# A change to a kernel

A Trainium2 kernel in raw Bass. Each change is traced through the code before it is run; then its result is given, and at the end why.

## The inputs

From the reference program:

~~~python
kernel_name = 'mk_flamingo_gated_d1_seqx_r4_8085e8'
~~~

The reference program's inputs, by name, type and shape:

~~~text
x: float32 [32, 100, 512]
ctx_1024: float32 [32, 361, 256]
g_xattn: float32 [1]
g_ffn: float32 [1]
L0_xattn_Wq: float32 [512, 2048]
L0_xattn_Wk: float32 [256, 2048]
L0_xattn_Wv: float32 [256, 2048]
L0_xattn_Wo: float32 [2048, 512]
L0_xattn_gq: float32 [128]
L0_xattn_gk: float32 [128]
L0_ffn_w_gate: float32 [2048, 512]
L0_ffn_w_up: float32 [2048, 512]
L0_ffn_w_down: float32 [512, 2048]
~~~

## The kernel

This version passes the check below. Parts that the changes do not touch are left out, as marked.

~~~python
import concourse.bass as bass
from concourse import mybir
from contextlib import ExitStack
F32 = mybir.dt.float32
BF16 = mybir.dt.bfloat16
ALU = mybir.AluOpType
ACT = mybir.ActivationFunctionType
AX_X = mybir.AxisListType.X
EPS = 1e-5
ROUND = 1.5 * 2.0 ** 23
QMAX = 127.0
def started(value):
    return not isinstance(value, int) or value > 0
def product(pe, out, w_hi, w_lo, m_hi, m_lo, first, last):
    pe.matmul(out, w_hi, m_hi, start=first, stop=False)
    pe.matmul(out, w_hi, m_lo, start=False, stop=False)
    return pe.matmul(out, w_lo, m_hi, start=False, stop=last)
def attention_block(nc, x, ctx, g_xattn, wq, wk, wv, wo, gq, gk, x1):
    B, SQ, DM = x.shape
    _, SK, DC = ctx.shape
    D = gq.shape[0]
    INNER = wq.shape[1]
    H = INNER // D
    P = 128
    PAIRS = B // 2
    QT = 2 * SQ
    G = 4
    NG = H // G
    UNITS = 2 * NG
    CM = DM // P
    CC = DC // P
    KVT = -(-SK // P)
    KV = [min(P, SK - t * P) for t in range(KVT)]
    SKP = SK + SK % 2
    SKF = KVT * P
    SQR = -(-SQ // 16) * 16
    NT = DM // P
    TWO = 2
    QD = G // TWO
    YB = NT // TWO
    PIECE = INNER // 2
# ... lines 42 to 73 left out
    def has_keys(u, last):
        return u + 2 < UNITS or not last
    def has_scores(u, last):
        return u + 1 < UNITS or not last
    def has_mixed(u, last):
        return u < UNITS or not last
    def more_queries(u, last):
        return u % 2 == 1 and ((u + 3) // 2 < NG or not last)
    AT_FIRST = {k: n for n, k in enumerate(shared_uses(True, False))}
    AT_LOOP = {k: n for n, k in enumerate(shared_uses(False, False))}
    AT_LAST = {k: n for n, k in enumerate(shared_uses(False, True))}
    USES = len(AT_LOOP)
    assert USES % 2 == 0
    def use(i, key):
        if isinstance(i, int) and i < 0:
            return AT_FIRST[key], AT_FIRST[key] % 2
        last = isinstance(i, int) and i == PAIRS - 1
        k = (AT_LAST if last else AT_LOOP)[key] + len(AT_FIRST)
        return i * USES + k, k % 2
    def unit(i, u):
        return i * UNITS + u
    def head(i, u, h):
        return i * (UNITS * G) + (u * G + h)
    def tile(i, u, t):
        return i * (UNITS * KVT) + (u * KVT + t)
    def keys_turned(i, u):
        return i * (UNITS // 2 * KVT * 16) + (u // 2 + 1) * (KVT * 16)
    def probs_turned(i, u):
        return i * (UNITS // 2 * 32) + (u // 2 + 1) * 32
    with ExitStack() as stack:
        def sb(name, shape, dt):
            return stack.enter_context(nc.sbuf_tensor(name, shape, dt))
        def sem(name):
            return stack.enter_context(nc.semaphore(name))
# ... lines 108 to 120 left out
        STAGES = len(slots)
# ... lines 122 to 126 left out
        ctxT_hi, ctxT_lo = sb("ctxT_hi", [P, 2, CC, SKP], BF16), sb("ctxT_lo", [P, 2, CC, SKP], BF16)
        xin = sb("xin", [SQ, 2, DM], F32)
        xT_hi, xT_lo = sb("xT_hi", [P, CM, QT], BF16), sb("xT_lo", [P, CM, QT], BF16)
        qT_hi, qT_lo = sb("qT_hi", [P, 2, G, QT], BF16), sb("qT_lo", [P, 2, G, QT], BF16)
# ... lines 131 to 133 left out
        yT = sb("yT", [P, NT, QT], F32)
        xres = sb("xres", [SQ, 2, DM], F32)
        ident, ones = sb("ident", [P, P], F32), sb("ones", [P, 2], F32)
        minus_half, zeros = sb("minus_half", [P, 2 * G], F32), sb("zeros", [P, P], BF16)
# ... lines 138 to 145 left out
        def bank(name):
            return stack.enter_context(nc.psum_tensor(name, [P, 512], F32))
# ... lines 148 to 157 left out
        x_in = [sem(f"x_in{b}") for b in range(2)]
        xres_in = [sem(f"xres_in{b}") for b in range(2)]
        x1_out = [sem(f"x1_out{b}") for b in range(2)]
        nat_hi_done, nat_ready = sem("nat_hi_done"), sem("nat_ready")
# ... lines 162 to 177 left out
        for w, hi, lo, n in ((wk, wk_hi, wk_lo, CC), (wq, wq_hi, wq_lo, CM), (wv, wv_hi, wv_lo, CC)):
# ... lines 179 to 181 left out
            if hi is wk_hi:
                WK_PIECES = len(pieces)
            if hi is wq_hi:
                WQ_PIECES = len(pieces)
        wo_heads = wo.rearrange("(h p) n -> p h n", p=P)
        PER = PIECE // DM
        for h in range(0, H, PER):
            pieces.append((wo_heads[:, h:h + PER, :], wo_hi[:, h:h + PER, :], wo_lo[:, h:h + PER, :]))
        def staged(n, like):
            s = slots[n % STAGES]
            return s if len(like.shape) == 2 else s.rearrange("p (h n) -> p h n", h=PER)
        block = stack.enter_context(nc.Block())
        @block.sync
        def _(sp):
# ... lines 196 to 198 left out
            def load_ctx(j, b):
                row = (j * 2 + b) * SK
                full = (KVT - 1) * P
                sp.dma_start(ctx_raw[:, b, 0:KVT - 1, :],
                             ctx_rows[bass.ds(row, full), :].rearrange("(t p) d -> p t d", p=P)
                             ).then_inc(ctx_in[b], 16)
                sp.dma_start(ctx_raw[0:KV[-1], b, KVT - 1, :],
                             ctx_rows[bass.ds(row + full, KV[-1]), :]).then_inc(ctx_in[b], 16)
            def load_x(j, b, dst, s):
                sp.dma_start(dst[:, b, :], x_rows[bass.ds((j * 2 + b) * SQ, SQ), :]).then_inc(s[b], 16)
            def store(i, b):
                sp.wait_ge(y_added, i * 2 + (b + 2))
                sp.dma_start(x1[bass.ds((i * 2 + b) * SQ, SQ), :], xres[:, b, :]).then_inc(x1_out[b], 16)
            def turn_keys(i, u, t):
                b, rows = u % 2, -(-KV[t] // 16) * 16
                sp.wait_ge(k_lo_done, tile(i, u, t) + 1)
                sp.sem_inc(sp_passed, 1)
                if t == 0 and started(unit(i, u) - 1):
                    sp.wait_ge(scored, head(i, u - 1, 0))
                    sp.sem_inc(sp_passed, 1)
                sp.dma_start_transpose(kT[:, b, :, :, t * P:t * P + rows].rearrange("p a h s -> p (a h) s"),
                                       ksplit[0:rows, t, :, :].rearrange("s a n -> s (a n)")).then_inc(kT_in[b], 16)
            def turn_probs(i, u, k):
                b = u % 2
                sp.wait_ge(p_lo_done, head(i, u, (k + 1) * TWO))
                sp.sem_inc(sp_passed, 1)
                sp.dma_start_transpose(pT[:, b, k, :, :, :, :].rearrange("p a h t q -> p (a h t) q"),
                                       psplit[:, k, :, :, :].rearrange("q a h s -> q (a h s)")
                                       ).then_inc(pT_in[b], 16)
            for b in range(2):
                load_ctx(0, b)
                load_x(0, b, xin, x_in)
            for n, (src, hi, lo) in enumerate(pieces):
                if n >= STAGES:
# ... lines 233 to 238 left out
            for b in range(2):
                load_x(0, b, xres, xres_in)
            turn_probs(-1, UNITS, 0), turn_probs(-1, UNITS, 1)
            turn_keys(-1, UNITS + 2, 0), turn_keys(-1, UNITS + 2, 1), turn_keys(-1, UNITS + 2, 2)
            turn_probs(-1, UNITS + 1, 0), turn_probs(-1, UNITS + 1, 1)
            def turn(i, u, last):
                if not last and u == 1:
                    for b in range(2):
                        sp.wait_ge(ctxT_hi_done, (i * 2 + b + 1) * CC)
                        sp.sem_inc(sp_passed, 1)
                        sp.wait_ge(nat_ready, (i * 2 + b + 1) * KVT)
                        sp.sem_inc(sp_passed, 1)
                        load_ctx(i + 1, b)
                        sp.wait_ge(xT_hi_done, i * 2 + b + 1)
                        load_x(i + 1, b, xin, x_in)
                if has_keys(u, last):
                    turn_keys(i, u + 2, 0), turn_keys(i, u + 2, 1), turn_keys(i, u + 2, 2)
                if has_scores(u, last):
                    turn_probs(i, u + 1, 0), turn_probs(i, u + 1, 1)
                if u == UNITS:
                    for b in range(2):
                        store(i, b)
                    if not last:
                        for b in range(2):
                            sp.wait_ge(x1_out[b], i * 16 + 16)
                            load_x(i + 1, b, xres, xres_in)
            with sp.Fori(0, PAIRS - 1) as i:
                for u in range(1, UNITS + 1):
                    turn(i, u, False)
            for u in range(1, UNITS + 1):
                turn(PAIRS - 1, u, True)
            for b in range(2):
                sp.wait_ge(x1_out[b], PAIRS * 16)
        @block.tensor
        def _(eng):
            pe = nc.tensor
            def shared_bank(i, key):
                n, k = use(i, key)
                if started(n - 1):
                    eng.wait_ge(shared_free, n - 1)
                return shared_ps[k]
            def keys(i, u, t):
                v = u % UNITS
                hg, b, n = v // 2, v % 2, tile(i, u, t)
                if t == 0 and v < 2:
                    first = isinstance(i, int) and i < 0
                    eng.wait_ge(shared_free, use(i if first or u >= UNITS else i - 1, ("ctx", b, CC - 1))[0] + 1)
                if started(n - 1):
# ... lines 287 to 293 left out
            def scores(i, u, h):
                v, n = u % UNITS, head(i, u, h)
                b, g = v % 2, v // 2 % 2
                if h == 0:
                    eng.wait_ge(kT_in[b], keys_turned(i, u))
                if started(n - 1):
                    eng.wait_ge(exp_done, n - 1)
                qs = slice(b * SQ, (b + 1) * SQ)
                product(pe, score_ps[h % 2][0:SQ, 0:SK], qT_hi[:, g, h, qs], qT_lo[:, g, h, qs],
                        kT[:, b, 0, h, 0:SK], kT[:, b, 1, h, 0:SK], True, True).then_inc(scored, 1)
            def mixed(i, u, c):
                v = u % UNITS
                b = v % 2
                ps = shared_bank(i, ("m", u, c))
                if c == 0:
                    eng.wait_ge(nat_ready, ((i + u // UNITS) * 2 + b + 1) * KVT)
                    eng.wait_ge(pT_in[b], probs_turned(i, u))
                for t in range(KVT):
                    cols, rows = slice(c * P, (c + 1) * P), slice(0, KV[t])
                    last = product(pe, ps[:, 0:G * SQ], nat_hi[rows, b, t, cols], nat_lo[rows, b, t, cols],
                                   pT[rows, b, :, 0, :, t, 0:SQ], pT[rows, b, :, 1, :, t, 0:SQ], t == 0, t == KVT - 1)
                last.then_inc(shared_done, 1)
            def turn_ctx(i, b, c):
                ps = shared_bank(i, ("ctx", b, c))
                if c == 0:
                    eng.wait_ge(ctx_in[b], (i + 2) * 32)
                for t in range(KVT):
                    last = pe.transpose(ps[:, t * P:t * P + KV[t]],
                                        ctx_raw[0:KV[t], b, t, c * P:(c + 1) * P], ident[0:KV[t], 0:KV[t]])
                last.then_inc(shared_done, 1)
            def turn_x(i, b):
                ps = shared_bank(i, ("x", b))
                eng.wait_ge(xhat_ready, (i + 1) * 2 + b + 1)
                for c in range(CM):
                    last = pe.transpose(ps[:, c * SQ:(c + 1) * SQ], xin[:, b, c * P:(c + 1) * P], ident[0:SQ, 0:SQ])
                last.then_inc(shared_done, 1)
            def queries(i, u, k):
                hg = (u + 3) // 2
                ps = shared_bank(i, ("q", u, k))
                if hg == NG and k == 0:
                    eng.wait_ge(shared_free, use(i, ("x", 1))[0] + 1)
                for j in range(TWO):
                    h = hg % NG * G + k * TWO + j
                    for c in range(CM):
                        last = product(pe, ps[:, j * QT:(j + 1) * QT], wq_hi[:, c, h * D:(h + 1) * D],
                                       wq_lo[:, c, h * D:(h + 1) * D], xT_hi[:, c, :], xT_lo[:, c, :],
                                       c == 0, c == CM - 1)
                last.then_inc(shared_done, 1)
            def query_squares(i, u):
                ps = shared_bank(i, ("qss", u))
                eng.wait_ge(q_sq_done, i * (NG * QD) + ((u + 3) // 2 + 1) * QD)
                for b in range(2):
                    for h in range(G):
                        last = pe.matmul(ps[0:SQ, b * G + h:b * G + h + 1], qsq[:, h, b * SQ:(b + 1) * SQ],
                                         ones[:, 0:1], start=True, stop=True)
                last.then_inc(shared_done, 1)
            def heads_out(i, u, k):
                hg = (u - 2) // 2
                ps = shared_bank(i, ("o", u, k))
                if k == 0:
                    eng.wait_ge(shared_free, use(i, ("m", u - 1, CC - 1))[0] + 1)
                for j in range(TWO):
                    h = k * TWO + j
                    cols = slice((hg * G + h) * D, (hg * G + h + 1) * D)
                    for c in range(CC):
                        last = product(pe, ps[:, j * QT:(j + 1) * QT], wv_hi[:, c, cols], wv_lo[:, c, cols],
                                       uT_hi[:, c, h, :], uT_lo[:, c, h, :], c == 0, c == CC - 1)
                last.then_inc(shared_done, 1)
            def project(i, u, m):
                hg = (u - 2) // 2
                out = y_ps[m // TWO][:, m % TWO * QT:(m % TWO + 1) * QT]
                if hg == 0 and m % TWO == 0:
                    eng.wait_ge(y_added, i * 2 + 1)
                    pe.matmul(y_ps[m // TWO][:, 0:TWO * QT], zeros[:, :], wk_hi[:, 0, 0:TWO * QT],
                              start=True, stop=False)
                for h in range(G):
                    if m == 0 and h % TWO == 0:
# ... lines 371 to 376 left out
            def turn_y(i, b):
                eng.wait_ge(y_free, (i + 1) * YB)
                for m in range(NT):
                    last = pe.transpose(y_ps[b][0:SQ, m * P:(m + 1) * P], yT[:, m, b * SQ:(b + 1) * SQ], ident[:, :])
                last.then_inc(y_turned, 1)
            def first_turn(i, u):
                keys(i, u + 2, 0), keys(i, u + 2, 1)
                scores(i, u + 1, 0), scores(i, u + 1, 1)
                keys(i, u + 2, 2)
                scores(i, u + 1, 2), scores(i, u + 1, 3)
                mixed(i, u, 0), mixed(i, u, 1)
            def two_turns(i, u, last):
                v = u + 1
                ku, su, qu = has_keys(u, last), has_scores(u, last), more_queries(u, last)
                kv, sv, mv = has_keys(v, last), has_scores(v, last), has_mixed(v, last)
                turn_b0 = turn_b1 = u == UNITS - 3 and not last
                new_x = u == UNITS - 5 and not last
                if ku:
                    keys(i, u + 2, 0), keys(i, u + 2, 1)
# ... lines 396 to 461 left out
            for u in range(1, UNITS, 2):
                two_turns(PAIRS - 1, u, True)
        @block.scalar
        def _(eng):
            act = nc.scalar
            def copy(out, in_):
                return act.activation(out, in_, ACT.Copy)
            def keys_square(i, u, t):
                eng.wait_ge(keys_done, tile(i, u, t) + 1)
                act.activation(ksq[0:KV[t], (u + t) % 2, :], keys_ps[(u + t) % 2][0:KV[t], :],
                               ACT.Square).then_inc(ksq_done, 1)
            def keys_hi(i, u, t):
                eng.wait_ge(khat_done, tile(i, u, t) + 1)
                if t == 0 and started(unit(i, u)):
                    eng.wait_ge(kT_in[1 - u % 2], keys_turned(i, u - 1))
                copy(ksplit[0:KV[t], t, 0, :], khat[0:KV[t], (u + t) % 2, :]).then_inc(k_hi_done, 1)
            def softmax_exp(i, u, h):
                v = u % UNITS
                b, r = v % 2, v % 2 * G + h
                eng.wait_ge(nbias_done, head(i, u, h) + 1)
                act.activation(prob[:, b, h, :], score_ps[h % 2][0:SQ, 0:SK], ACT.Exp, bias=nbias[:, b, h:h + 1],
                               scale=qrs[:, v // 2 % 2, r:r + 1], accum_out=den[:, b, h:h + 1]).then_inc(exp_done, 1)
            def probs_hi(i, u, h):
                b = u % 2
                if h == 0 and started(unit(i, u)):
                    eng.wait_ge(pT_in[1 - b], probs_turned(i, u - 1))
                eng.wait_ge(rden_done, head(i, u, h) + 1)
                act.activation(psplit[0:SQ, h // TWO, 0, h % TWO, 0:SK], prob[:, b, h, :], ACT.Copy,
                               scale=rden[:, b, h:h + 1]).then_inc(p_hi_done, 1)
            def mixed_hi(i, u, c):
                n, k = use(i, ("m", u, c))
                eng.wait_ge(shared_done, n + 1)
                copy(uT_hi[:, c, :, (u % 2) * SQ:(u % 2 + 1) * SQ],
                     shared_ps[k][:, 0:G * SQ].rearrange("p (h q) -> p h q", h=G)).then_inc(u_hi_done, 1)
            def turn_ctx_hi(i, b, c):
                n, k = use(i, ("ctx", b, c))
                eng.wait_ge(shared_done, n + 1)
                copy(ctxT_hi[:, b, c, 0:SK], shared_ps[k][:, 0:SK]).then_inc(ctxT_hi_done, 1)
            def turn_x_hi(i, b):
                n, k = use(i, ("x", b))
                eng.wait_ge(shared_done, n + 1)
                copy(xT_hi[:, :, b * SQ:(b + 1) * SQ],
                     shared_ps[k][:, 0:CM * SQ].rearrange("p (c q) -> p c q", c=CM)).then_inc(xT_hi_done, 1)
            def queries_square(i, u, k):
                n, p = use(i, ("q", u, k))
                eng.wait_ge(shared_done, n + 1)
                act.activation(qsq[:, k * TWO:(k + 1) * TWO, :],
                               shared_ps[p][:, 0:TWO * QT].rearrange("p (h q) -> p h q", h=TWO),
                               ACT.Square).then_inc(q_sq_done, 1)
            def queries_hi(i, u, k):
                n, p = use(i, ("q", u, k))
                g, heads = (u + 3) // 2 % 2, slice(k * TWO, (k + 1) * TWO)
                eng.wait_ge(shared_done, n + 1)
                ps = shared_ps[p][:, 0:TWO * QT].rearrange("p (h q) -> p h q", h=TWO)
                act.activation(qT_hi[:, g, heads, :], ps, ACT.Copy, scale=gqk[:, 0:1]).then_inc(q_hi_done, 1)
            def heads_out_hi(i, u, k):
                n, p = use(i, ("o", u, k))
                eng.wait_ge(shared_done, n + 1)
                copy(oT_hi[:, k * TWO:(k + 1) * TWO, :],
                     shared_ps[p][:, 0:TWO * QT].rearrange("p (h q) -> p h q", h=TWO)).then_inc(o_hi_done, 1)
            def first_turn(i, u):
                keys_square(i, u + 2, 0), keys_square(i, u + 2, 1), keys_hi(i, u + 2, 0)
                softmax_exp(i, u + 1, 0), softmax_exp(i, u + 1, 1)
                keys_square(i, u + 2, 2), keys_hi(i, u + 2, 1), keys_hi(i, u + 2, 2)
                probs_hi(i, u + 1, 0), softmax_exp(i, u + 1, 2), probs_hi(i, u + 1, 1), softmax_exp(i, u + 1, 3)
                mixed_hi(i, u, 0)
                probs_hi(i, u + 1, 2), probs_hi(i, u + 1, 3)
                mixed_hi(i, u, 1)
            def two_turns(i, u, last):
                v = u + 1
                ku, su, qu = has_keys(u, last), has_scores(u, last), more_queries(u, last)
                kv, sv, mv = has_keys(v, last), has_scores(v, last), has_mixed(v, last)
                turn_b0 = turn_b1 = u == UNITS - 3 and not last
                new_x = u == UNITS - 5 and not last
                if ku:
                    keys_square(i, u + 2, 0), keys_square(i, u + 2, 1)
# ... lines 538 to 609 left out
            def weights_hi(first, end):
                for n in range(first, end):
                    src, hi, lo = pieces[n]
                    eng.wait_ge(w_in[n % STAGES], 16 * (n // STAGES + 1))
                    copy(hi, staged(n, hi)).then_inc(w_hi_done, 1)
# ... lines 615 to 633 left out
            for u in range(1, UNITS, 2):
                two_turns(PAIRS - 1, u, True)
        @block.vector
        def _(eng):
            dve = nc.vector
            def low(out, in_, hi):
                return dve.tensor_tensor(out, in_, hi, ALU.subtract)
            def sum_keys(i, u, t):
                k = (u + t) % 2
                eng.wait_ge(ksq_done, tile(i, u, t) + 1)
                dve.tensor_reduce(kss[0:KV[t], k, :], ksq[0:KV[t], k, :].rearrange("p (h d) -> p h d", h=G),
                                  AX_X, ALU.add).then_inc(kss_done, 1)
            def scale_keys(i, u, t):
                k, n = (u + t) % 2, tile(i, u, t)
                eng.wait_ge(krs_done, n + 1)
                if started(n - 1):
                    eng.wait_ge(k_lo_done, n - 1)
                rs = krs[0:KV[t], k, :].unsqueeze(2).broadcast_to([KV[t], G, D])
                dve.tensor_tensor(khat[0:KV[t], k, :].rearrange("p (h d) -> p h d", h=G),
                                  keys_ps[k][0:KV[t], :].rearrange("p (h d) -> p h d", h=G),
                                  rs, ALU.mult).then_inc(khat_done, 1)
            def row_max(i, u, h):
                b = u % 2
                eng.wait_ge(scored, head(i, u, h) + 1)
                dve.tensor_reduce(nmax[:, b, h:h + 1], score_ps[h % 2][0:SQ, 0:SK], AX_X, ALU.max,
                                  negate=True).then_inc(nmax_done, 1)
            def row_bias(i, u, h):
                v = u % UNITS
                b, r = v % 2, v % 2 * G + h
                if h == 0:
                    eng.wait_ge(qrs_done, i * NG + u // 2 + 1)
                eng.wait_ge(nmax_done, head(i, u, h) + 1)
                dve.tensor_tensor(nbias[:, b, h:h + 1], nmax[:, b, h:h + 1], qrs[:, v // 2 % 2, r:r + 1],
                                  ALU.mult).then_inc(nbias_done, 1)
            def row_sum(i, u, h):
                b = u % 2
                eng.wait_ge(exp_done, head(i, u, h) + 1)
                dve.reciprocal(rden[:, b, h:h + 1], den[:, b, h:h + 1]).then_inc(rden_done, 1)
            def probs_lo(i, u, h):
                b = u % 2
                eng.wait_ge(p_hi_done, head(i, u, h) + 1)
                dve.scalar_tensor_tensor(out=psplit[0:SQ, h // TWO, 1, h % TWO, 0:SK], in0=prob[:, b, h, :],
                                         scalar=rden[:, b, h:h + 1], in1=psplit[0:SQ, h // TWO, 0, h % TWO, 0:SK],
                                         op0=ALU.mult, op1=ALU.subtract).then_inc(p_lo_done, 1)
            def mixed_lo(i, u, c):
                n, k = use(i, ("m", u, c))
                eng.wait_ge(u_hi_done, i * (UNITS * CC) + (u * CC + c + 1))
                cols = slice((u % 2) * SQ, (u % 2 + 1) * SQ)
                low(uT_lo[:, c, :, cols], shared_ps[k][:, 0:G * SQ].rearrange("p (h q) -> p h q", h=G),
                    uT_hi[:, c, :, cols]).then_inc(shared_free, 1)
            def turn_ctx_lo(i, b, c):
                n, k = use(i, ("ctx", b, c))
                eng.wait_ge(ctxT_hi_done, ((i + 1) * 2 + b) * CC + c + 1)
                low(ctxT_lo[:, b, c, 0:SK], shared_ps[k][:, 0:SK],
                    ctxT_hi[:, b, c, 0:SK]).then_inc(shared_free, 1)
            def turn_x_lo(i, b):
                n, k = use(i, ("x", b))
                eng.wait_ge(xT_hi_done, (i + 1) * 2 + b + 1)
                cols = slice(b * SQ, (b + 1) * SQ)
                low(xT_lo[:, :, cols], shared_ps[k][:, 0:CM * SQ].rearrange("p (c q) -> p c q", c=CM),
                    xT_hi[:, :, cols]).then_inc(shared_free, 1)
            def x_stats(i, b):
                eng.wait_ge(x_in[b], (i + 2) * 16)
                dve.bn_stats(ln_st[:, b, :], xin[:, b, :]).then_inc(ln_st_done, 1)
                eng.wait_ge(ln_st_done, (i + 1) * 2 + b + 1)
                eng.sem_inc(dve_passed, 1)
                dve.bn_aggr(ln_mv[:, b, :], ln_st[:, b, :]).then_inc(ln_mv_done, 1)
            def layernorm(i, b):
                eng.wait_ge(ln_rstd_done, (i + 1) * 2 + b + 1)
                dve.tensor_scalar(xin[:, b, :], xin[:, b, :], ln_mv[:, b, 0:1], ln_rstd[:, b:b + 1],
                                  ALU.subtract, ALU.mult).then_inc(xhat_ready, 1)
            def queries_lo(i, u, k):
                n, p = use(i, ("q", u, k))
                g, heads = (u + 3) // 2 % 2, slice(k * TWO, (k + 1) * TWO)
                eng.wait_ge(q_hi_done, i * (NG * QD) + ((u + 3) // 2 * QD + k + 1))
                dve.scalar_tensor_tensor(out=qT_lo[:, g, heads, :],
                                         in0=shared_ps[p][:, 0:TWO * QT].rearrange("p (h q) -> p h q", h=TWO),
                                         scalar=gqk[:, 0:1], in1=qT_hi[:, g, heads, :], op0=ALU.mult,
                                         op1=ALU.subtract).then_inc(shared_free, 1)
            def query_squares_out(i, u):
                n, k = use(i, ("qss", u))
                eng.wait_ge(shared_done, n + 1)
                if started(i * NG + (u + 3) // 2):
                    eng.wait_ge(qrs_done, i * NG + (u + 3) // 2)
                dve.tensor_scalar(qvar[:, :], shared_ps[k][0:SQ, 0:2 * G], D * EPS, None,
                                  ALU.add).then_inc(shared_free, 1)
            def heads_out_lo(i, u, k):
                n, p = use(i, ("o", u, k))
                eng.wait_ge(o_hi_done, i * (NG * QD) + ((u - 2) // 2 * QD + k + 1))
                low(oT_lo[:, k * TWO:(k + 1) * TWO, :],
                    shared_ps[p][:, 0:TWO * QT].rearrange("p (h q) -> p h q", h=TWO),
                    oT_hi[:, k * TWO:(k + 1) * TWO, :]).then_inc(shared_free, 1)
            def project_out(i, k):
                eng.wait_ge(y_done, i * YB + k + 1)
                dve.tensor_copy(yT[:, k * TWO:(k + 1) * TWO, :],
                                y_ps[k][:, 0:TWO * QT].rearrange("p (h q) -> p h q", h=TWO)).then_inc(y_free, 1)
            def residual(i, b):
                eng.wait_ge(y_turned, i * 2 + (b + 1))
                eng.wait_ge(xres_in[b], i * 16 + 16)
                dve.scalar_tensor_tensor(out=xres[:, b, :], in0=y_ps[b][0:SQ, :], scalar=gate[0:SQ, 0:1],
                                         in1=xres[:, b, :], op0=ALU.mult,
                                         op1=ALU.add).then_inc(y_added, 1)
            def first_turn(i, u):
                sum_keys(i, u + 2, 0), scale_keys(i, u + 2, 0), sum_keys(i, u + 2, 1)
                for h in range(2):
                    row_max(i, u + 1, h), row_bias(i, u + 1, h)
                scale_keys(i, u + 2, 1), sum_keys(i, u + 2, 2), row_sum(i, u + 1, 0), scale_keys(i, u + 2, 2)
                row_max(i, u + 1, 2), row_max(i, u + 1, 3), row_bias(i, u + 1, 2), row_sum(i, u + 1, 1)
                probs_lo(i, u + 1, 0), row_bias(i, u + 1, 3)
                probs_lo(i, u + 1, 1), row_sum(i, u + 1, 2)
                mixed_lo(i, u, 0)
                row_sum(i, u + 1, 3), probs_lo(i, u + 1, 2)
                mixed_lo(i, u, 1)
                probs_lo(i, u + 1, 3)
            def two_turns(i, u, last):
                v = u + 1
                ku, su, qu = has_keys(u, last), has_scores(u, last), more_queries(u, last)
                kv, sv, mv = has_keys(v, last), has_scores(v, last), has_mixed(v, last)
                turn_b0 = turn_b1 = u == UNITS - 3 and not last
                new_x = u == UNITS - 5 and not last
                if ku:
                    sum_keys(i, u + 2, 0), scale_keys(i, u + 2, 0), sum_keys(i, u + 2, 1)
# ... lines 756 to 799 left out
                if turn_b1:
                    turn_ctx_lo(i, 1, 0), turn_ctx_lo(i, 1, 1)
                if u == 1 and not last:
                    x_stats(i, 0)
                if sv:
# ... lines 805 to 818 left out
                if mv:
                    mixed_lo(i, v, 0)
                if u == 1 and not last:
                    x_stats(i, 1)
                if sv:
# ... lines 824 to 828 left out
                if v == UNITS:
                    residual(i, 0), residual(i, 1)
            eng.sem_inc(y_added, 1)
            x_stats(-1, 0), x_stats(-1, 1)
            layernorm(-1, 0), layernorm(-1, 1)
# ... lines 834 to 838 left out
            def weights_lo(first, end):
                for n in range(first, end):
                    src, hi, lo = pieces[n]
                    eng.wait_ge(w_hi_done, n + 1)
                    low(lo, staged(n, hi), hi).then_inc(w_lo_done, 1)
# ... lines 844 to 865 left out
            for u in range(1, UNITS, 2):
                two_turns(PAIRS - 1, u, True)
        @block.gpsimd
        def _(eng):
            pool = nc.gpsimd
            def key_scale(i, u, t):
                k, n = (u + t) % 2, tile(i, u, t)
                eng.wait_ge(kss_done, n + 1)
                eng.sem_inc(pool_passed, 1)
                pool.tensor_scalar(kvar[0:KV[t], k, :], kss[0:KV[t], k, :], 1.0 / D, EPS,
                                   ALU.mult, ALU.add).then_inc(kvar_done, 1)
                eng.wait_ge(kvar_done, n + 1)
                pool.tensor_tensor(krs[0:KV[t], k, :], kvar[0:KV[t], k, :], minus_half[0:KV[t], 0:G],
                                   ALU.pow).then_inc(krs_done, 1)
            def keys_lo(i, u, t):
                eng.wait_ge(k_hi_done, tile(i, u, t) + 1)
                pool.tensor_tensor(ksplit[0:KV[t], t, 1, :], khat[0:KV[t], (u + t) % 2, :], ksplit[0:KV[t], t, 0, :],
                                   ALU.subtract).then_inc(k_lo_done, 1)
            def query_scale(i, u):
                n, k = use(i, ("qss", u))
                eng.wait_ge(shared_free, n + 1)
                pool.tensor_tensor(qrs[:, (u + 3) // 2 % 2, :], qvar[:, :], minus_half[0:SQ, 0:2 * G],
                                   ALU.pow).then_inc(qrs_done, 1)
            def deviation(i, b):
                n = (i + 1) * 2 + b + 1
                eng.wait_ge(ln_mv_done, n)
                eng.sem_inc(pool_passed, 1)
                pool.tensor_scalar(ln_var[:, b:b + 1], ln_mv[:, b, 1:2], EPS, None,
                                   ALU.add).then_inc(ln_var_done, 1)
                eng.wait_ge(ln_var_done, n)
                pool.tensor_tensor(ln_rstd[:, b:b + 1], ln_var[:, b:b + 1], minus_half[0:SQ, 0:1],
                                   ALU.pow).then_inc(ln_rstd_done, 1)
            def split_ctx(i, b, t):
                if t == 0:
                    eng.wait_ge(ctx_in[b], (i + 2) * 32)
                    eng.sem_inc(pool_passed, 1)
                    if not (isinstance(i, int) and i < 0):
                        eng.wait_ge(shared_done, use(i, ("m", UNITS - 2 + b, CC - 1))[0] + 1)
                        eng.sem_inc(pool_passed, 1)
                raw = ctx_raw[0:KV[t], b, t, :]
                pool.tensor_copy(nat_hi[0:KV[t], b, t, :], raw).then_inc(nat_hi_done, 1)
                eng.wait_ge(nat_hi_done, ((i + 1) * 2 + b) * KVT + t + 1)
                pool.tensor_tensor(nat_lo[0:KV[t], b, t, :], raw, nat_hi[0:KV[t], b, t, :],
                                          ALU.subtract).then_inc(nat_ready, 1)
            def first_turn(i, u):
                key_scale(i, u + 2, 0), key_scale(i, u + 2, 1), keys_lo(i, u + 2, 0)
                key_scale(i, u + 2, 2), keys_lo(i, u + 2, 1), keys_lo(i, u + 2, 2)
            def two_turns(i, u, last):
                v = u + 1
                ku, kv, qu = has_keys(u, last), has_keys(v, last), more_queries(u, last)
                new_ctx = v == UNITS and not last
                if new_ctx:
                    split_ctx(i, 0, 0), split_ctx(i, 0, 1)
                if ku:
                    key_scale(i, u + 2, 0)
                if u == UNITS - 5 and not last:
                    deviation(i, 1)
                if ku:
# ... lines 924 to 931 left out
                if kv:
                    key_scale(i, v + 2, 1), keys_lo(i, v + 2, 0), key_scale(i, v + 2, 2)
                if u == 1 and not last:
                    deviation(i, 0)
                if kv:
# ... lines 937 to 949 left out
            eng.wait_ge(consts_ready, 4)
            eng.sem_inc(consts_ready, 1)
            deviation(-1, 0), deviation(-1, 1)
            for b in range(2):
# ... lines 954 to 964 left out
            for u in range(1, UNITS, 2):
                two_turns(PAIRS - 1, u, True)
def ffn_block(nc, x1, g_ffn, w_gate, w_up, w_down, out):
    TOK, DM = x1.shape
    F = w_gate.shape[0]
    P = 128
    TILES = TOK // P
    CM, FT = DM // P, F // P
    CH = 512
    FC = F // CH
    OB = CH // P
    HB = 2 * OB
    HG = FT // HB
    HALF = HB * P
    AC = 4
    WIDE = FT * DM
    assert TOK % P == 0 and TILES % 2 == 1 and TILES > 3 and HG == 2
    TURNS = (TILES - 3) // 2
    with ExitStack() as stack:
        def sb(name, shape, dt):
            return stack.enter_context(nc.sbuf_tensor(name, shape, dt))
        def sem(name):
            return stack.enter_context(nc.semaphore(name))
# ... lines 988 to 996 left out
        gdown = sb("gdown", [P, 1], F32)
        xin, xres = sb("xin2", [P, 2, DM], F32), sb("xres2", [P, 2, DM], F32)
        xq = sb("xq", [P, DM], F32)
        xqb = sb("xqb", [P, DM], BF16)
# ... lines 1001 to 1010 left out
        def bank(name, dt=F32):
            return stack.enter_context(nc.psum_tensor(name, [P, 2048 // mybir.dt.size(dt)], dt))
# ... lines 1013 to 1016 left out
        pool_passed, dve_passed, sp_passed = sem("pool2_passed"), sem("dve2_passed"), sem("sp2_passed")
        w_in = [sem(f"wf_in{n}") for n in range(6)]
        abs_done, total_done, wtot_done, wscale_done, winv_done, gdown_done = (
            sem(n) for n in ("abs_done", "total_done", "wtot_done", "wscale_done", "winv_done", "gdown_done"))
        clipped, tern, w_turned, w_ready = sem("clipped"), sem("tern"), sem("w_turned"), sem("w_ready")
        xin_in, xres_in, out_done = ([sem(f"{n}{k}") for k in range(2)] for n in ("xin2_in", "xres2_in", "out_done"))
        st_done, mv_done, var_done, rstd_done, xhat_done = (
            sem(n) for n in ("st_done", "mv_done", "var_done", "rstd_done", "xhat2_done"))
        xmax_done, xstep_done, xinv_done, gus_done, xq_done, xq_cast = (
            sem(n) for n in ("xmax_done", "xstep_done", "xinv_done", "gus_done", "xq_done", "xq_cast"))
        xqT_in = [sem(f"xqT_in{s}") for s in range(2)]
        gate_done, up_done, sil_done, hid_done = (sem(n) for n in ("gate_done", "up_done", "sil_done", "hid_done"))
        hmaxs_done, hmax_done, hstep_done, hinv_done, ds_done, hq_done, hq_cast = (
            sem(n) for n in ("hmaxs_done", "hmax_done", "hstep_done", "hinv_done", "ds_done", "hq_done", "hq_cast"))
        down_done, res_done = (sem(n) for n in ("down_done", "res_done"))
        hT_in = [[sem(f"hT_in{s}{a}") for a in range(2)] for s in range(2)]
        def steps(eng, step):
            with eng.Fori(0, TURNS) as j:
                for s in range(2):
                    step(j * 2 + s, s, True, True)
            for t in range(2 * TURNS, TILES):
                step(t, t % 2, t + 1 < TILES, t + 2 < TILES)
        block = stack.enter_context(nc.Block())
        @block.sync
        def _(sp):
            sp.dma_start(gate[:, 0:1], g_ffn.partition_broadcast(P)).then_inc(small_in, 16)
            def load(t, s, dst, done):
                sp.dma_start(dst[:, s, :], x1[bass.ds(t * P, P), :]).then_inc(done[s], 16)
            def turn_hidden(t, s):
                for a in range(2):
                    sp.wait_ge(hq_cast, t * 2 + (a + 1))
                    sp.sem_inc(sp_passed, 1)
                    sp.dma_start_transpose(hT[:, s, a * HB:(a + 1) * HB, :],
                                           hq[:, s, a * HALF:(a + 1) * HALF]).then_inc(hT_in[s][a], 16)
            def turn_x(t, s):
                sp.wait_ge(xq_cast, t + 1)
                sp.sem_inc(sp_passed, 1)
                sp.dma_start_transpose(xqT[:, s, :, :], xqb[:, :]).then_inc(xqT_in[s], 16)
            def step(t, s, ahead1, ahead2):
                if ahead2 and not (isinstance(t, int) and t + 3 >= TILES):
                    sp.wait_ge(xq_done, t + 2)
                    load(t + 3, 1 - s, xin, xin_in)
                if ahead2:
                    turn_x(t + 2, s)
                if ahead1:
                    turn_hidden(t + 1, 1 - s)
                sp.wait_ge(res_done, t + 2)
                sp.dma_start(out[bass.ds(t * P, P), :], xres[:, s, :]).then_inc(out_done[s], 16)
                if ahead2:
                    sp.wait_ge(out_done[s], (t - s) * 8 + 16)
                    load(t + 2, s, xres, xres_in)
            for w, src in enumerate((w_gate, w_up, w_down)):
                tiles = src.rearrange("(t p) n -> p t n", p=P)
                half = raw[w].shape[1] // 2
                for a in range(2):
                    rows = slice(a * half, (a + 1) * half)
                    sp.dma_start(raw[w][:, rows, :], tiles[:, rows, :]).then_inc(w_in[2 * w + a], 16)
                if w == 0:
                    for t in range(2):
                        load(t, t, xin, xin_in), load(t, t, xres, xres_in)
            sp.wait_ge(xq_done, 1)
            load(2, 0, xin, xin_in)
            turn_x(0, 0)
            turn_x(1, 1)
            turn_hidden(0, 0)
            steps(sp, step)
            sp.wait_ge(out_done[0], (TILES + 1) // 2 * 16)
            sp.wait_ge(out_done[1], TILES // 2 * 16)
        @block.gpsimd
        def _(eng):
            pool = nc.gpsimd
            pool.memset(ident[:, :], 0.0).then_inc(ident_zero, 1)
            pool.memset(ones[:, :], 1.0).then_inc(consts_ready, 1)
            pool.memset(minus_half[:, :], -0.5).then_inc(consts_ready, 1)
            eng.wait_ge(ident_zero, 1)
            pool.affine_select(out=ident[:, :], in_=ident[:, :], compare_op=ALU.not_equal, fill=1.0, base=0,
                               pattern=[[-1, P]], channel_multiplier=1).then_inc(consts_ready, 1)
            def deviation(t):
                eng.wait_ge(mv_done, t + 1)
                eng.sem_inc(pool_passed, 1)
                pool.tensor_scalar(var[:, :], mv[:, 1:2], EPS, None, ALU.add).then_inc(var_done, 1)
                eng.wait_ge(var_done, t + 1)
                pool.tensor_tensor(rstd[:, :], var[:, :], minus_half[:, :], ALU.pow).then_inc(rstd_done, 1)
            def step(t, s, ahead1, ahead2):
                if ahead2 and not (isinstance(t, int) and t + 3 >= TILES):
                    deviation(t + 3)
            deviation(0), deviation(1), deviation(2)
            steps(eng, step)
        @block.tensor
        def _(eng):
            pe = nc.tensor
            eng.wait_ge(consts_ready, 3)
            def total(w):
                cols = slice(w * AC, (w + 1) * AC)
                eng.wait_ge(abs_done, (w + 1) * AC)
                if w > 0:
                    eng.wait_ge(wtot_done, w)
                pe.matmul(down_ps[0][:, cols], ones[:, :], asum[:, cols], start=True, stop=True).then_inc(total_done, 1)
            total(0), total(1)
            n = 0
            for w in range(3):
                if w == 1:
                    total(2)
                eng.wait_ge(tern, w + 1)
                for a in range(CM if w < 2 else FT):
                    for o in range(0, FT if w < 2 else CM, OB):
                        if started(n - 1):
                            eng.wait_ge(w_ready, n - 1)
                        for k in range(OB):
                            last = pe.transpose(gate_ps[n % 2][:, k * P:(k + 1) * P],
                                                raw[w][:, o + k, a * P:(a + 1) * P], ident[:, :])
                        last.then_inc(w_turned, 1)
                        n += 1
            def gate_up(t, s):
                eng.wait_ge(xqT_in[s], (t - s) * 8 + 16)
                for f in range(FC):
                    for w, ps, free, done in ((gT, gate_ps, sil_done, gate_done), (uT, up_ps, hid_done, up_done)):
                        if started(t * FC + (f - 1)):
                            eng.wait_ge(free, t * FC + (f - 1))
                        for c in range(CM):
                            last = pe.matmul(ps[f % 2][:, :], xqT[:, s, c, :], w[:, c, f * CH:(f + 1) * CH],
                                             start=c == 0, stop=c == CM - 1)
                        last.then_inc(done, 1)
            def down(t, s):
                eng.wait_ge(res_done, t + 1)
                for f in range(FT):
                    if f % HB == 0:
                        eng.wait_ge(hT_in[s][f // HB], (t - s) * 8 + 16)
                    last = pe.matmul(down_ps[s][:, :], hT[:, s, f, :], dT[:, f, :], start=f == 0, stop=f == FT - 1)
                last.then_inc(down_done, 1)
            def step(t, s, ahead1, ahead2):
                if ahead1:
                    gate_up(t + 1, 1 - s)
                down(t, s)
            eng.wait_ge(w_ready, 3 * WIDE // CH)
            gate_up(0, 0)
            steps(eng, step)
        @block.scalar
        def _(eng):
            act = nc.scalar
            eng.wait_ge(small_in, 16)
            act.activation(gate[:, 1:2], gate[:, 0:1], ACT.Tanh).then_inc(gate_ready, 1)
            piece = WIDE // AC
            def abs_sums(w):
                for a in range(AC):
                    k = w * AC + a
                    if a % (AC // 2) == 0:
                        eng.wait_ge(w_in[2 * w + a // (AC // 2)], 16)
                    if started(k - 1):
                        eng.wait_ge(abs_done, k - 1)
                    act.activation(hid[:, k % 2, 0:piece], flat[w][:, a * piece:(a + 1) * piece], ACT.Abs,
                                   accum_out=asum[:, k:k + 1]).then_inc(abs_done, 1)
            abs_sums(0), abs_sums(1)
            n = 0
            for w in range(3):
                if w == 1:
                    abs_sums(2)
                for a in range(CM if w < 2 else FT):
                    for o in range(0, FT if w < 2 else CM, OB):
                        eng.wait_ge(w_turned, n + 1)
                        dst = (gT, uT, dT)[w][:, a, o * P:(o + OB) * P]
                        act.activation(dst, gate_ps[n % 2][:, :], ACT.Copy, bias=-ROUND).then_inc(w_ready, 1)
                        n += 1
            def cast_x(t, s, before):
                eng.wait_ge(xq_done, t + 1)
                if before:
                    eng.wait_ge(xqT_in[1 - s], (t - 1 - (1 - s)) * 8 + 16)
                act.activation(xqb[:, :], xq[:, :], ACT.Copy, bias=-ROUND).then_inc(xq_cast, 1)
            def gate_up(t, s):
                eng.wait_ge(gus_done, t + 1)
                for f in range(FC):
                    eng.wait_ge(gate_done, t * FC + (f + 1))
                    if started(t * FC + (f - 1)):
                        eng.wait_ge(hid_done, t * FC + (f - 1))
                    act.activation(sil[:, f % 2, :], gate_ps[f % 2][:, :], ACT.Silu,
                                   scale=gus[:, s, 0:1]).then_inc(sil_done, 1)
            def cast_hidden(t, s):
                eng.wait_ge(hinv_done, t + 1)
                for a in range(2):
                    cols = slice(a * HALF, (a + 1) * HALF)
                    act.activation(hid[:, s, cols], hid[:, s, cols], ACT.Copy, bias=ROUND,
                                   scale=hinv[:, s:s + 1]).then_inc(hq_done, 1)
                    eng.wait_ge(hq_done, t * 2 + (a + 1))
                    act.activation(hq[:, s, cols], hid[:, s, cols], ACT.Copy, bias=-ROUND).then_inc(hq_cast, 1)
            def step(t, s, ahead1, ahead2):
                if ahead1:
                    gate_up(t + 1, 1 - s)
                if ahead2:
                    cast_x(t + 2, s, True)
                if ahead1:
                    cast_hidden(t + 1, 1 - s)
            cast_x(0, 0, False)
            cast_x(1, 1, True)
            gate_up(0, 0)
            cast_hidden(0, 0)
            steps(eng, step)
        @block.vector
        def _(eng):
            dve = nc.vector
            def x_stats(t, s):
                eng.wait_ge(xin_in[s], (t - s) * 8 + 16)
                dve.bn_stats(st[:, :], xin[:, s, :]).then_inc(st_done, 1)
                eng.wait_ge(st_done, t + 1)
                eng.sem_inc(dve_passed, 1)
                dve.bn_aggr(mv[:, :], st[:, :]).then_inc(mv_done, 1)
            def x_quant(t, s):
                eng.wait_ge(rstd_done, t + 1)
                dve.tensor_scalar(xin[:, s, :], xin[:, s, :], mv[:, 0:1], rstd[:, 0:1],
                                  ALU.subtract, ALU.mult).then_inc(xhat_done, 1)
                eng.wait_ge(xhat_done, t + 1)
                dve.tensor_reduce(xmax[:, :], xin[:, s, :], AX_X, ALU.max,
                                  apply_absolute_value=True).then_inc(xmax_done, 1)
                eng.wait_ge(xmax_done, t + 1)
                dve.tensor_scalar(xstep[:, :], xmax[:, :], EPS, 1.0 / QMAX, ALU.max, ALU.mult).then_inc(xstep_done, 1)
                eng.wait_ge(xstep_done, t + 1)
                dve.reciprocal(xinv[:, :], xstep[:, :]).then_inc(xinv_done, 1)
                dve.tensor_scalar(gus[:, s, :], wscale[:, 0:2], xstep[:, 0:1], None, ALU.mult).then_inc(gus_done, 1)
                eng.wait_ge(xinv_done, t + 1)
                if started(t):
                    eng.wait_ge(xq_cast, t)
                dve.tensor_scalar(xq[:, :], xin[:, s, :], xinv[:, 0:1], ROUND, ALU.mult, ALU.add).then_inc(xq_done, 1)
            def hidden(t, s):
                eng.wait_ge(gus_done, t + 1)
                for f in range(FC):
                    cols = slice(f * CH, (f + 1) * CH)
                    eng.wait_ge(up_done, t * FC + (f + 1))
                    eng.wait_ge(sil_done, t * FC + (f + 1))
                    dve.scalar_tensor_tensor(out=hid[:, s, cols], in0=up_ps[f % 2][:, :], scalar=gus[:, s, 1:2],
                                             in1=sil[:, f % 2, :], op0=ALU.mult, op1=ALU.mult).then_inc(hid_done, 1)
                    eng.wait_ge(hid_done, t * FC + (f + 1))
                    dve.tensor_reduce(hmaxs[:, f:f + 1], hid[:, s, cols], AX_X, ALU.max,
                                      apply_absolute_value=True).then_inc(hmaxs_done, 1)
            def hidden_quant(t, s):
                eng.wait_ge(hmaxs_done, (t + 1) * FC)
                dve.tensor_reduce(hmax[:, :], hmaxs[:, :], AX_X, ALU.max).then_inc(hmax_done, 1)
                eng.wait_ge(hmax_done, t + 1)
                dve.tensor_scalar(hstep[:, :], hmax[:, :], EPS, 1.0 / QMAX, ALU.max, ALU.mult).then_inc(hstep_done, 1)
                eng.wait_ge(hstep_done, t + 1)
                dve.reciprocal(hinv[:, s:s + 1], hstep[:, :]).then_inc(hinv_done, 1)
                dve.tensor_scalar(ds[:, s:s + 1], hstep[:, :], gdown[:, 0:1], None, ALU.mult).then_inc(ds_done, 1)
            def residual(t, s):
                eng.wait_ge(down_done, t + 1)
                eng.wait_ge(ds_done, t + 1)
                eng.wait_ge(xres_in[s], (t - s) * 8 + 16)
                dve.scalar_tensor_tensor(out=xres[:, s, :], in0=down_ps[s][:, :], scalar=ds[:, s:s + 1],
                                         in1=xres[:, s, :], op0=ALU.mult, op1=ALU.add).then_inc(res_done, 1)
            def step(t, s, ahead1, ahead2):
                if ahead2:
                    x_quant(t + 2, s)
                if ahead1:
                    hidden(t + 1, 1 - s)
                    hidden_quant(t + 1, 1 - s)
                if ahead2 and not (isinstance(t, int) and t + 3 >= TILES):
                    x_stats(t + 3, 1 - s)
                residual(t, s)
# ... lines 1272 to 1302 left out
def build(nc, x, ctx, g_xattn, g_ffn, wq, wk, wv, wo, gq, gk, w_gate, w_up, w_down, out):
    B, SQ, DM = x.shape
    x1 = nc.dram_tensor("x1_rows", [B * SQ, DM], F32, kind="Internal").ap()
    attention_block(nc, x, ctx, g_xattn, wq, wk, wv, wo, gq, gk, x1)
    ffn_block(nc, x1, g_ffn, w_gate, w_up, w_down, out.rearrange("b s d -> (b s) d"))
_INS = ["x", "ctx_1024", "g_xattn", "g_ffn", "L0_xattn_Wq", "L0_xattn_Wk", "L0_xattn_Wv", "L0_xattn_Wo",
        "L0_xattn_gq", "L0_xattn_gk", "L0_ffn_w_gate", "L0_ffn_w_up", "L0_ffn_w_down"]
def kernel(**inputs):
# ... lines 1311 to 1315 left out
    for name in _INS:
        a = np.ascontiguousarray(inputs[name])
        arrays[f"in_{name}"] = a
        args.append(nc.dram_tensor(f"in_{name}", a.shape, mybir.dt.from_np(a.dtype), kind="ExternalInput").ap())
    out = nc.dram_tensor("out", inputs["x"].shape, F32, kind="ExternalOutput").ap()
# ... lines 1321 to 1324 left out
~~~

## The check

Each version is built for the chip and then run in the instruction-level simulator with its race detector on. The run must end, and the outputs must be finite and agree with the reference within bounds. A version can fail by a data race, a semaphore race, a deadlock, NaN or inf, wrong values, a read of memory that it has not written, or a refusal by the build. The simulator fills memory that was never written with NaN and refuses most reads of bytes that still belong to an earlier tile.

## Change 1, to the kernel above

~~~diff
--- before.py
+++ after.py
@@ -1053,18 +1053,18 @@
                 sp.sem_inc(sp_passed, 1)
                 sp.dma_start_transpose(xqT[:, s, :, :], xqb[:, :]).then_inc(xqT_in[s], 16)
             def step(t, s, ahead1, ahead2):
-                if ahead2 and not (isinstance(t, int) and t + 3 >= TILES):
-                    sp.wait_ge(xq_done, t + 2)
-                    load(t + 3, 1 - s, xin, xin_in)
                 if ahead2:
                     turn_x(t + 2, s)
+                    if not (isinstance(t, int) and t + 3 >= TILES):
+                        sp.wait_ge(xq_done, t + 2)
+                        load(t + 3, 1 - s, xin, xin_in)
                 if ahead1:
                     turn_hidden(t + 1, 1 - s)
+                    if not (isinstance(t, int) and t == 0):
+                        sp.wait_ge(out_done[1 - s], (t - 1 - (1 - s)) * 8 + 16)
+                        load(t + 1, 1 - s, xres, xres_in)
                 sp.wait_ge(res_done, t + 2)
                 sp.dma_start(out[bass.ds(t * P, P), :], xres[:, s, :]).then_inc(out_done[s], 16)
-                if ahead2:
-                    sp.wait_ge(out_done[s], (t - s) * 8 + 16)
-                    load(t + 2, s, xres, xres_in)
             for w, src in enumerate((w_gate, w_up, w_down)):
                 tiles = src.rearrange("(t p) n -> p t n", p=P)
                 half = raw[w].shape[1] // 2
@@ -1177,14 +1177,16 @@
                         dst = (gT, uT, dT)[w][:, a, o * P:(o + OB) * P]
                         act.activation(dst, gate_ps[n % 2][:, :], ACT.Copy, bias=-ROUND).then_inc(w_ready, 1)
                         n += 1
-            def cast_x(t, s, before):
+            def cast_x(t, s, before=True):
                 eng.wait_ge(xq_done, t + 1)
                 if before:
                     eng.wait_ge(xqT_in[1 - s], (t - 1 - (1 - s)) * 8 + 16)
                 act.activation(xqb[:, :], xq[:, :], ACT.Copy, bias=-ROUND).then_inc(xq_cast, 1)
-            def gate_up(t, s):
+            def gate_up(t, s, next_x):
                 eng.wait_ge(gus_done, t + 1)
                 for f in range(FC):
+                    if f == 2 and next_x:
+                        cast_x(t + 1, 1 - s)
                     eng.wait_ge(gate_done, t * FC + (f + 1))
                     if started(t * FC + (f - 1)):
                         eng.wait_ge(hid_done, t * FC + (f - 1))
@@ -1200,14 +1202,10 @@
                     act.activation(hq[:, s, cols], hid[:, s, cols], ACT.Copy, bias=-ROUND).then_inc(hq_cast, 1)
             def step(t, s, ahead1, ahead2):
                 if ahead1:
-                    gate_up(t + 1, 1 - s)
-                if ahead2:
-                    cast_x(t + 2, s, True)
-                if ahead1:
+                    gate_up(t + 1, 1 - s, ahead2)
                     cast_hidden(t + 1, 1 - s)
             cast_x(0, 0, False)
-            cast_x(1, 1, True)
-            gate_up(0, 0)
+            gate_up(0, 0, True)
             cast_hidden(0, 0)
             steps(eng, step)
         @block.vector
~~~

### Trace

1. Hunks in order.
   - Sync `step`: the xin load for t+3 (slot 1-s, `xin_in[1-s]`) moves behind `turn_x(t + 2, s)`.
   - Sync `step`: the xres reload changes from t+2 in slot s, after the store of t, to t+1 in slot 1-s, after `turn_hidden(t + 1, 1 - s)`. It now waits on `out_done[1 - s]`, and its guard is `not (isinstance(t, int) and t == 0)`.
   - Scalar `cast_x`: `before` gets the default True.
   - Scalar `gate_up`: gets `next_x` and runs `cast_x(t + 1, 1 - s)` at f == 2.
   - Scalar `step` and prologue: the separate `cast_x` calls go, apart from `cast_x(0, 0, False)`. Buffers: xq, xqb, xqT.

2. Sizes first. `HB = 2 * OB` with OB = 512/128 = 4 gives HB = 8. `HG == 2` gives FT = 16, so F = 2048 and FC = 4. Index f == 2 therefore occurs once in each `gate_up`, and no cast is skipped.

3. Does the moved cast name the right tile and slot? In `step(t, s)` the call is `gate_up(t + 1, 1 - s, ahead2)`, and inside it `cast_x` gets tile t+2 and slot 1-(1-s) = s. That equals the removed `cast_x(t + 2, s, True)`. The prologue's `gate_up(0, 0, True)` makes `cast_x(1, 1)`, which waits `xq_done` >= 2 and `xqT_in[0]` >= (1-1-0)*8+16 = 16. Those are the former values.

4. Can the earlier cast let `turn_x(t + 2, s)` overwrite xqT slot s while TensorE reads it for tile t? Before reaching f == 2 the scalar queue has passed `eng.wait_ge(gate_done, t * FC + (f + 1))` at f = 1 for tile t+1, that is (t+1)*4+2. TensorE issues tile t's eight chains before that one, and the Trainium skill's TensorE page says matmuls start and complete in program order. So the reads of tile t are finished. The transpose then waits `xq_cast` >= t+3. This hazard is closed.

5. xqb and xq. The cast waits for the previous transpose out of xqb through `xqT_in[1 - s]`. VectorE rewrites xq only after `eng.wait_ge(xq_cast, t)`. Both remain ordered.

6. Is there a cycle through the scalar move? In a step, VectorE issues `x_quant(t + 2, s)` before `hidden(t + 1, ...)`, so `xq_done` t+3 does not depend on sil of tile t+1. `x_quant(t + 2)` needs `xq_cast` >= t+2, and that cast sits in the preceding `gate_up(t)` at f == 2. For t = 0 it is the prologue cast of tile 1. The VectorE prologue is left out. The old scalar order put `cast_x(1, 1, True)` ahead of `gate_up(0, 0)`, so `xq_done` 2 already came without any sil increment. Nothing cyclic appears.

7. Sync xin move. `turn_x(t + 2)` waits `xq_cast` t+3, which comes from x_quant(t+2), whose data xin(t+2) was loaded a step earlier. The load of t+3 into slot 1-s still follows `sp.wait_ge(xq_done, t + 2)`. VectorE waits for t+3 only in `x_stats(t + 3, 1 - s)`, after hidden(t+1), while the scalar cast can proceed inside gate_up(t+1). The load is later but reachable.

8. Now xres by hand. The prologue does `load(t, t, xin, xin_in), load(t, t, xres, xres_in)` for t = 0 and 1. So xres slot 0 holds tile 0 and slot 1 holds tile 1, each with a 16 coming on its semaphore.
   - A middle trip, t = 1, s = 1: wait `out_done[0]` >= (1-1-0)*8+16 = 16, then load tile 2 into slot 0. Correct.
   - t = 2, s = 0: wait `out_done[1]` >= (2-1-1)*8+16 = 16, then load tile 3 into slot 1. Correct in itself.
   - Last, t = TILES-2: loads tile TILES-1. At t = TILES-1, `ahead1` is False and nothing is loaded.

9. What happens at t = 0? Does the guard suppress the reload? `steps` opens `with eng.Fori(0, TURNS) as j:` and calls `step(j * 2 + s, s, True, True)`. Here TOK = 3200 gives TILES = 25 and TURNS = 11, so tile 0 is handled inside this loop, where t is an expression in the loop variable and not a Python int. The kernel's own helper `started` uses the same distinction. The integer calls begin at `2 * TURNS` >= 2. So `isinstance(t, int) and t == 0` is never true, and the guard never suppresses anything.

10. Trip j = 0, s = 0 in numbers: `sp.wait_ge(out_done[1], (0 - 1 - 1) * 8 + 16)` is a wait for 0 and passes at once. Then `load(1, 1, xres, xres_in)` runs: tile 1 is loaded into xres slot 1 a second time. The bytes are the same as in the prologue load, so the values alone do not go wrong here.

11. Is the second write ordered with the first? The first load signals its completion on `xres_in[1]`. The sync queue never waits on it, and the first wait on it is VectorE's in `residual(1, 1)`, which belongs to step 1. Between the two loads sync waits on `xq_done`, `xq_cast` and `hq_cast`, none of which derives from xres slot 1. The Trainium skill's DMA page says two DMAs on the same queue are not ordered and that only the full completion semaphore proves landing. So sync issues the second DMA write to the same SBUF bytes without having waited on the first load's own semaphore.

12. Is the second write ordered with VectorE? `residual(1, 1)` waits `xres_in[1]` >= (1-1)*8+16 = 16, which the prologue load alone can satisfy. Then `dve.scalar_tensor_tensor(out=xres[:, s, :], ..., in1=xres[:, s, :]` reads and writes slot 1 with no wait for the repeated load's own increment on `xres_in[1]`. Its other waits, `down_done` >= 2 and `ds_done` >= 2, do not cover that DMA. If the DMA landed late it would erase the residual result.

13. Later trips on slot 1. The semaphore is 32 after the duplicate. For tile 3 the wait is (3-1)*8+16 = 32, already met before the real load of tile 3, which takes it to 48. Every odd tile's residual is thus one load short of its guard. Slot 0 keeps its count: 16 for tile 0, 32 for tile 2. The extra increments block nothing, since all waits are `wait_ge`.

14. Which class does this fall under? The shared counter might also raise a semaphore-race question. But any access that the short waits of steps 12 and 13 leave unprotected is a memory conflict. Wrong values are only possible: in most timings the load would land before the long down projection ends.

15. Weighing: the scalar move and the xin move hold up. The fault is the `t == 0` guard, dead inside the hardware loop, which repeats the tile 1 load and shifts `xres_in[1]` by 16. It is present on every schedule. The forecast is a data race on xres slot 1, with a semaphore-race report as the next most likely label.

Verdict before the run: it fails with a data race (chance of passing: 4 in 100).

### Result

The version failed with a data race.

~~~text
RaceCondition: Single-core race (core 0)
READ(xres2) without proper synchronization with prior op WRITE(xres2) that updates xres2_in1 to 208, but this READ only waited on xres2_in1 >= 192. The prior op is SDMA packets on HWDGE queue of SP (qSPDynamicHW) engines 0,1,2,3,4,5,6,7,8,9,10,11,12,13,14,15 (#978 on engine 0).
Prior Instruction I-5894 :  SP DMACopy wait:S[out_done1]>=176 out=[dt.float32@xres2_set+512:[[1024, 128], [1, 512]]] in=[dt.float32@x1_rows_set+1507328:[[512, 128], [1, 512]]] queue=qSPDynamicHW mode=Copy oob_is_err=True cce_op=AluOpType.bypass single_packet=False ant_dge_precooked=True  update:S[xres2_in1]+=16
Current Instruction I-7172 : DVE TensorScalarPtr wait:S[xres2_in1]>=192 out=[dt.float32@xres2_set+512:[[1024, 128], [1, 512]]] in=[dt.float32@down_ps1_set:[[512, 128], [1, 512]], dt.float32@down_scale_set+1:[[2, 128], [1, 1]], dt.float32@xres2_set+512:[[1024, 128], [1, 512]]] op0=AluOpType.mult reverse0=False op1=AluOpType.add reverse1=False apply_transpose=False is_tensor_scalar_addr=False is_scalar_tensor_tensor=True is_tensor_tensor_scan=False negate_second_output=False  update:S[res_done]++1
~~~

## Trying a fix

Steps 9 to 13 found it: the dead `t == 0` guard repeats tile 1's load. The message shows step 13's shift at tile 23: the reload takes `xres2_in1` to 208, while `residual` waits only for (23-1)*8+16 = 192. Slot 1 needs exactly one load per tile.

~~~diff
--- before.py
+++ after.py
@@ -1061,7 +1061,6 @@
                 if ahead1:
                     turn_hidden(t + 1, 1 - s)
-                    if not (isinstance(t, int) and t == 0):
-                        sp.wait_ge(out_done[1 - s], (t - 1 - (1 - s)) * 8 + 16)
-                        load(t + 1, 1 - s, xres, xres_in)
+                    sp.wait_ge(out_done[1 - s], (t - 1 - (1 - s)) * 8 + 16)
+                    load(t + 1, 1 - s, xres, xres_in)
                 sp.wait_ge(res_done, t + 2)
                 sp.dma_start(out[bass.ds(t * P, P), :], xres[:, s, :]).then_inc(out_done[s], 16)
@@ -1074,5 +1073,6 @@
                 if w == 0:
                     for t in range(2):
-                        load(t, t, xin, xin_in), load(t, t, xres, xres_in)
+                        load(t, t, xin, xin_in)
+                    load(0, 0, xres, xres_in)
             sp.wait_ge(xq_done, 1)
             load(2, 0, xin, xin_in)
~~~

Tile 1 is now loaded only in step 0, after a wait for 0, before `residual(1, 1)` needs 16. Tile 3 reaches 32 and tile 23 reaches 192, matching the waits. Each reload follows the store of its slot's previous tile. The load comes later, but its issue does not depend on tile 1's residual, so no cycle appears. The main risk is a second fault from the moved cast or the left-out vector prologue, hidden by this stop. Chance of passing: 92 in 100.

The patched version passed the check.

The pass confirms that with one slot 1 load per tile the residual's wait counts its own load. The patch cures the fault; the patched version was not run on a chip. Tile 1's residual rows are no longer fetched in the prologue but behind `turn_hidden(1, 1)`. The moved cast and the moved xin load passed with the rest, and no run tested them alone.

## Why change 1 failed

The deciding rule comes from the message and the code, and agrees with the Trainium skill's DMA page: a wait on a DMA's semaphore proves that its data landed only if it reaches that DMA's full increment. Before the change, two prologue loads and one reload per later tile kept each slot's count equal to its residual's wait. A chip has no guard here either and could use stale xres or lose the residual (not run).

The trace in hindsight. The forecast was right. Steps 9, 10 and 13 decided it, and they hold. Step 14's remark on when the load lands "in most timings" was a guess that the run does not measure.

The result settles step 13 directly. The write-against-write pair of step 11 and the tile 1 pair of step 12 are not the pair named; the patched version loads tile 1 only once, so it has neither. Step 6 rested partly on the left-out VectorE prologue; the patched version keeps the scalar move and passes, which supports its closing.

To carry over. When a reload inside a hardware loop is shifted to another tile and its first trip is guarded by `isinstance(t, int)`, check whether that trip ever has an integer t. Whatever guards the reload, recount every load on the slot's semaphore against the consumer's wait.
